# A change to a kernel

A Trainium2 kernel in raw Bass. Each change is traced through the code before it is run; then its result is given, and at the end why.

## The inputs

From the reference program:

~~~python
kernel_name = 'mk_vit_tower_postln_d4_tok_img1024_r4_c03c64'
~~~

The reference program's inputs, by name, type and shape:

~~~text
x: float32 [32, 3, 128, 128]
L0_tok_W: float32 [256, 768]
L0_tok_b: float32 [256]
L0_attn_qkv_w: float32 [768, 256]
L0_attn_q_norm_w: float32 [16]
L0_attn_q_norm_b: float32 [16]
L0_attn_k_norm_w: float32 [16]
L0_attn_k_norm_b: float32 [16]
L0_attn_proj_w: float32 [256, 256]
L0_attn_proj_b: float32 [256]
L0_ffn_norm_scale: float32 [256]
L0_ffn_w_router: float32 [8, 256]
L0_ffn_w_up: float32 [8, 1408, 256]
L0_ffn_w_down: float32 [8, 256, 704]
L1_attn_Wq: float32 [256, 256]
L1_attn_Wk: float32 [256, 256]
L1_attn_Wv: float32 [256, 256]
L1_attn_Wo: float32 [256, 256]
L1_attn_Wbet: float32 [256, 16]
L1_attn_Wf: float32 [256, 16]
L1_attn_norm_w: float32 [256]
L1_ffn_W_r: float32 [256, 256]
L1_ffn_W_k: float32 [256, 256]
L1_ffn_W_v: float32 [256, 256]
L1_ffn_mu_r: float32 [256]
L1_ffn_mu_k: float32 [256]
L2_attn_w_qkv: float32 [768, 256]
L2_attn_w_out: float32 [256, 256]
L2_ffn_controller: float32 [256, 16, 4]
L2_ffn_f1: float32 [256, 16, 4, 64]
L2_ffn_f2: float32 [16, 4, 64, 256]
L2_ffn_bias: float32 [16, 4, 64]
L3_attn_W: float32 [256, 256]
L3_attn_b: float32 [256]
L3_ffn_weight_int8: int8 [256, 256]
L3_ffn_weight_scale: float32 [256, 1]
L3_ffn_bias: float32 [256]
~~~

## The kernel

This version passes the check below. Parts that the changes do not touch are left out, as marked.

~~~python
from contextlib import ExitStack
import concourse.bass as bass
from concourse import mybir
ALU = mybir.AluOpType
ACT = mybir.ActivationFunctionType
AX = mybir.AxisListType
F32 = mybir.dt.float32
BF16 = mybir.dt.bfloat16
I32 = mybir.dt.int32
U32 = mybir.dt.uint32
I8 = mybir.dt.int8
P = 128
# ... lines 13 to 15 left out
TOK = 64
T = IMAGES * TOK // P
# ... lines 18 to 20 left out
HD = D // HEADS
# ... lines 22 to 26 left out
E = 8
# ... lines 28 to 36 left out
CG = 4
MAGIC = 12582912.0
class Tally:
    def __init__(self, eng, sem, turn=0, per=0):
        self.eng, self.sem, self.base, self.n = eng, sem, turn * per, 0
# ... lines 42 to 53 left out
class Sems:
    def __init__(self, nc, ctx, phase):
        self.nc, self.phase, self.made = nc, phase, {}
        ctx.callback(self.retire)
    def retire(self):
        self.nc.clear_and_free_semaphores(list(self.made.values()))
        self.nc.all_engine_barrier()
    def __call__(self, name):
        if name not in self.made:
            self.made[name] = self.nc.alloc_semaphore(f"{self.phase}_{name}")
        return self.made[name]
def kept(dve, dst, src):
    return dve.tensor_scalar(dst, src, 1.0, None, ALU.mult)
def transposes(pe, out, src, ident, chunks):
    for c in range(chunks):
        ins = pe.transpose(out[:, c, :], src[:, c * P:(c + 1) * P], ident)
    return ins
def attention_pe(pe, sem, turn, p, s, B, ident, ident_bf, mask, maskT, stage):
    v = turn * PAIR + p + 1
# ... lines 73 to 77 left out
    if stage in ("scores_a", "scores_b", "shifted_a", "shifted_b"):
        half = stage[-1] == "b"
# ... lines 80 to 84 left out
        first = stage.startswith("scores")
        rows = HD if first else HD + 1
        for k in range(2):
            r = 2 * half + k
            bank = B[2 * half + k].rearrange("p (c n) -> p c n", c=HC)
            pe.matmul(B[2 * half + k], ident_bf, mask if first else maskT, start=True, stop=False)
            for c in range(HC):
                a = s["qT"][SLOT * r:SLOT * r + rows, c, :]
                b = s["kT"][SLOT * r:SLOT * r + rows, c, :]
                ins = pe.matmul(bank[:, c, :], a if first else b, b if first else a,
                                start=False, stop=(c == HC - 1))
        ins.then_inc(sem("scores_made" if first else "shifted_made"), 1)
# ... lines 97 to 99 left out
    if stage == "pv":
        pe.wait_ge(sem("probs"), turn * 4 + 2 + p + 1)
# ... lines 102 to 116 left out
def attention_act(act, sem, turn, p, s, B, stage, scale):
    v = turn * PAIR + p + 1
# ... lines 119 to 126 left out
    if stage in ("exp_a", "exp_b"):
        half = stage == "exp_b"
        act.wait_ge(sem("shifted_made"), turn * 4 + 2 * half + p + 1)
        pt = s["PT"].rearrange("p (c r) n -> p r c n", r=HR)
        for k in range(2):
            r = 2 * half + k
# ... lines 133 to 140 left out
def attention_dve(dve, sem, turn, p, s, B, tally, stage):
    v = turn * PAIR + p + 1
    if stage == "max":
        neg = heads(s["q_ext"])[:, :, HD].rearrange("p (c r) -> p r c", r=HR)
        for half in range(2):
            dve.wait_ge(sem("scores_made"), turn * 4 + 2 * half + p + 1)
            for k in range(2):
                r = 2 * half + k
# ... lines 149 to 161 left out
def score_matmuls(pe, S, QT, KT, masks=None):
# ... lines 163 to 176 left out
        ins = pe.transpose(out[:, c * P:(c + 1) * P], probs[:, c * P:(c + 1) * P], ident)
# ... lines 178 to 202 left out
def vit_tower(nc, io, out):
    ctx = ExitStack()
    with ctx:
        def sb(name, shape, dt=F32, where=ctx):
            return where.enter_context(nc.sbuf_tensor(name, shape, dt))
        banks = ctx.enter_context(nc.psum_tensor("banks", [P, 8, 512], F32))
# ... lines 209 to 217 left out
        with nc.Block() as block:
            @block.sync
            def _(sp):
# ... lines 221 to 224 left out
            def _(dve):
# ... lines 226 to 237 left out
def rsqrt_pool(pool, sem_in, value, ap, half, sem_out):
    pool.wait_ge(sem_in, value)
    pool.tensor_tensor(ap, ap, half, ALU.pow).then_inc(sem_out, 1)
def embed_and_first_attention(nc, io, banks, H, ident, minus_half, scores_all, top, which, xn_rows, fetch_constants):
    with ExitStack() as ctx:
        def sb(name, shape, dt=F32):
            return ctx.enter_context(nc.sbuf_tensor(name, shape, dt))
        sem = Sems(nc, ctx, "a")
# ... lines 246 to 284 left out
        S = banks[:, 0:4, :]
# ... lines 286 to 300 left out
        first = [(w_tok, "tok_w"), (b_tok, "tok_b")]
# ... lines 302 to 304 left out
        def ticks(steps):
            for tick in range(T + 3):
                for lag, step in steps:
                    if 0 <= tick - lag < T:
                        step(tick - lag)
        with nc.Block() as block:
            @block.sync
            def _(sp):
# ... lines 313 to 315 left out
                for dst, name in first:
                    sp.dma_start(dst[:], io[name]).then_inc(sem("first_weights"), 16)
                load(0)
                for dst, name in second:
                    sp.dma_start(dst[:], io[name]).then_inc(sem("second_weights"), 16)
                load(1)
                for dst, name in third:
                    sp.dma_start(dst[:], io[name]).then_inc(sem("third_weights"), 16)
# ... lines 324 to 338 left out
            def _(pool):
# ... lines 340 to 351 left out
                ticks([(0, residual), (2, ln_rstd), (2, rms_rstd)])
            @block.tensor
            def _(pe):
# ... lines 355 to 368 left out
                def project(t):
                    pe.wait_ge(sem("oT_copied"), t + 1)
                    for c in range(DC):
                        ins = pe.matmul(PROJ, oT[:, c, :], w_proj[:, c, :], start=(c == 0), stop=(c == 1))
                    ins.then_inc(sem("projected"), 1)
# ... lines 374 to 386 left out
                def values(t):
                    if t >= 2:
                        pe.wait_ge(sem("added"), t - 1)
                    if t:
                        pe.wait_ge(sem("v_copied"), t)
                    value_matmuls(pe, V, hT, w_qkv[:, :, 2 * D:3 * D]).then_inc(sem("v_made"), 1)
# ... lines 393 to 422 left out
                pe.wait_ge(sem("first_weights"), 16 * len(first))
                pe.wait_ge(sem("third_weights"), 16 * len(third))
                pe.wait_ge(sem("k_cols"), 1)
                ticks([(0, embed), (2, turn_out), (0, turn_h), (2, project), (1, scores), (0, queries_keys), (0, values),
                       (3, turn_xn), (1, turn_p), (0, turn_qk), (3, route_scores), (1, attend)])
            @block.scalar
            def _(act):
# ... lines 430 to 437 left out
                def squares(t):
# ... lines 439 to 487 left out
                ticks([(2, copy_oT), (0, copy_hT), (0, squares), (1, exponent), (0, head_guess), (0, copy_v), (3, copy_xnT),
                       (1, copy_PT), (0, copy_qk), (2, rms)])
            @block.vector
            def _(dve):
# ... lines 492 to 597 left out
                dve.wait_ge(sem("first_weights"), 16 * len(first))
                dve.wait_ge(sem("third_weights"), 16 * len(third))
                ticks([(0, embedded), (2, add), (1, shift), (0, head_sums), (2, normed), (0, scale_heads), (1, copy_PT),
# ... lines 601 to 615 left out
def expert_layer(nc, ctx, sem, io, banks, ident, const, const_in, scores_all, top, which, gate, xn_rows, token_rows,
# ... lines 617 to 628 left out
    both = sb("both", [P, T, E], BF16)
# ... lines 630 to 634 left out
    need, ends, first = (sb(n, [P, E]) for n in ("need", "ends", "first"))
# ... lines 636 to 765 left out
    def scalar(act):
# ... lines 767 to 771 left out
        def gate_values(j):
# ... lines 773 to 776 left out
            act.activation(s[:, 0:4, :].rearrange("p c n -> p (c n)"), out[:, 0:4 * P], ACT.Silu)
            act.wait_ge(sem("tail_made"), j + 1)
            act.activation(s[:, 4, :], out[:, 4 * P:5 * P], ACT.Silu)
            act.activation(s[0:HLAST, 5, :], out[HLAST:P, 5 * P:6 * P], ACT.Silu).then_inc(sem("silu"), 1)
# ... lines 781 to 786 left out
        act.activation(named[:, 1, :, :], slot_hot[:, :, :], ACT.Copy, scale=const["lane"][:, 0:1]
# ... lines 788 to 797 left out
    def choose_slots(dve, tally):
# ... lines 799 to 823 left out
        tally.mark(dve.tensor_tensor(first[:, :], ends[:, :], need[:, :], ALU.subtract))
# ... lines 825 to 827 left out
        tally.mark(dve.tensor_scalar(first[:, :], first[:, :], float(P), None, ALU.mult))
# ... lines 829 to 834 left out
        tally.mark(dve.tensor_tensor(where[:, :, :], where[:, :, :], bcast(first[:, :], 1, T), ALU.add))
# ... lines 836 to 911 left out
def vit_rest(nc, io, banks, H, ident, ident_bf, minus_half, const, const_in, scores_all, top, which, gate, xn_rows,
             token_rows, spare):
    chains = {n: nc.dram_tensor(f"chains_{n}", (CG, P, HD * TOK), F32).ap() for n in "qkvo"}
    rates = nc.dram_tensor("rates", (CG, 2, IMAGES // CG, HEADS, TOK), F32).ap()
    inter = nc.dram_tensor("inter", (T * GPT, ME, D), F32).ap()
    with ExitStack() as ctx:
        def sb(name, shape, dt=F32):
            return ctx.enter_context(nc.sbuf_tensor(name, shape, dt))
        sem = Sems(nc, ctx, "f")
# ... lines 921 to 929 left out
        def load_o(sp, t):
            load_chains(sp, chains["o"], oTc, t, sem(f"o_in{t % SLOTS_IN}"))
# ... lines 932 to 949 left out
        with ExitStack() as work:
# ... lines 951 to 955 left out
                                       xn_rows, token_rows, lambda sp: [load(sp) for load in loads])
            delta = delta_layer(nc, work_sem, io, banks, H, ident, minus_half, token_rows, gate, chains, rates, front,
                                delta_chain_buffers(nc, work), experts["all_sent"],
                                [sem(f"stored_o{g}") for g in range(CG)], first_loads,
                                scale_w_o)
            loads.extend([delta["early_loads"], fetch_weights])
            with nc.Block() as block:
                @block.sync
                def _(sp):
                    experts["sync"](sp)
                    delta["sync"](sp)
                @block.gpsimd
                def _(pool):
                    clear(pool)
                    experts["gpsimd"](pool)
                    delta["gpsimd"](pool)
                @block.tensor
                def _(pe):
                    experts["tensor"](pe)
                    delta["tensor"](pe)
                @block.scalar
                def _(act):
                    experts["scalar"](act)
                    delta["scalar"](act)
                @block.vector
                def _(dve):
                    experts["vector"](dve)
                    delta["vector"](dve)
        perm_t = sb("perm_t", [P, T, P])
        sel = sb("sel", [P, DC, ME, T * GPT])
        f1 = [sb(f"f1_{g}", [P, ME // 4, DC, FE]) for g in range(EARLY)]
        f2 = [sb(f"f2_{g}", [2 * FE, ME // 8, D]) for g in range(EARLY)]
        f1.append(arena[:, 0:ME // 4 * DC * FE].rearrange("p (e c f) -> p e c f", c=DC, f=FE))
        f2.append(arena[:, ME // 4 * DC * FE:ME // 4 * DC * FE + ME // 8 * D].rearrange("p (e d) -> p e d", d=D))
        f_in = [sem(f"in{g}") for g in range(4)]
        def fetch_experts(sp):
            for g in range(EARLY):
                sp.dma_start(f1[g][:, :, :, :], io["f1"][g]).then_inc(f_in[g], 16)
                sp.dma_start(f2[g][:, :, :], io["f2"][g]).then_inc(f_in[g], 16)
        def next_o(sp, t):
            sp.wait_ge(sem(f"stored_o{2 * t // (IMAGES // CG)}"), 16)
            load_o(sp, t)
        middle_layers(nc, io, banks, H, ident, ident_bf, minus_half, keep, perm_t, sel, weights, next_o,
# ... lines 999 to 1006 stand in the diff
    ng = IMAGES // CG * TOK
    return {"w": sb("w_delta", [P, DC, 3 * D]), "w_rate": sb("w_rate", [P, DC, 2 * HEADS]), "ys": sb("ys", [P, YS, 2, D]),
            "stats": [sb(f"stats_d{p}", [P, 6]) for p in range(2)], "agg": sb("agg_d", [P, T, 2]),
            "shift": sb("shift_d", [P, T]),
            "xT": [sb(f"xT_d{p}", [P, DC, ng]) for p in range(2)], "made": sb("made", [P, 6, ng]),
            "rate_made": sb("rate_made", [2 * HEADS, ng])}
def delta_chain_buffers(nc, ctx):
    def sb(name, shape, dt=F32):
        return ctx.enter_context(nc.sbuf_tensor(name, shape, dt))
    b = {n: sb(f"chain_{n}", [P, CG, HD, TOK]) for n in "qkvo"}
    b.update({n: sb(n, [P, TOK, CG, HD]) for n in ("ka", "kb", "q_by_time")})
    b["rate"] = sb("rate", [P, CG, 2, TOK])
    b.update({n: sb(n, [P, CG, TOK]) for n in ("n2", "rn", "rn_tmp")})
    b["f"] = sb("f", [P, 2, 2, TOK])
    return b
def delta_layer(nc, sem, io, banks, H, ident, minus_half, token_rows, gate, chains, rates, front, chain, all_sent,
                stored_o, first_loads, prepare):
    IG = IMAGES // CG
    NT = IG * TOK // P
    w, w_rate, rate_made = (front[n] for n in ("w", "w_rate", "rate_made"))
    zeros = front["ys"][:, 0, :, :].rearrange("p k d -> p (k d)")
    stats, agg, shift, xT = (front[n] for n in ("stats", "agg", "shift", "xT"))
    ys = [front["ys"][:, p, :, :] for p in range(YS)]
    made_all = front["made"]
    made = [made_all[:, m, :] for m in range(6)]
    q, k, v, o = (chain[n] for n in "qkvo")
    ka, kb, qt = (chain[n] for n in ("ka", "kb", "q_by_time"))
    rate, n2, rn, tmp, f = (chain[n] for n in ("rate", "n2", "rn", "rn_tmp", "f"))
    states = "p n m -> p (n m)"
    def by_state(ap):
# ... lines 1037 to 1044 stand in the diff
    S = [state(0), state(2)]
    o_sum = banks[:, 5, 0:CG * HD].rearrange("p (g v) -> p g v", g=CG)
    small = banks[:, 4, :].rearrange("p (n g v) -> p n g v", g=CG, v=HD)
    read, u = small[:, 0, :, :], small[:, 1, :, :]
# ... lines 1049 to 1055 stand in the diff
        return banks[:, t % 2, 0:D].rearrange("p (c n) -> p c n", c=DC)
    def rate_bank():
        return banks[0:2 * HEADS, 1, :]
    def ticks(steps, last):
        for tick in range(last):
# ... lines 1061 to 1066 stand in the diff
    def sync(sp):
        def load_rows(t):
            sp.dma_start(ys[t % YS][:, :, :], token_rows[0:2 * T * P, :]
                         .rearrange("(k t p) d -> t p k d", k=2, p=P)[t]).then_inc(sem(f"ys{t % YS}"), 16)
# ... lines 1071 to 1114 stand in the diff
    def tensor(pe):
        def turn(t):
            if t >= 2:
                pe.wait_ge(sem("xT_copied"), t - 1)
            if t % NT == 1 and t > NT:
                pe.wait_ge(sem("rate_made"), t // NT)
            pe.wait_ge(sem("ln_done"), t + 1)
# ... lines 1122 to 1127 stand in the diff
                    for c in range(DC):
                        ins = pe.matmul(banks[:, 2 + m, :], w[:, c, m * P:(m + 1) * P], xT[g % 2][:, c, :],
# ... lines 1130 to 1153 stand in the diff
        def add_outer(t):
            for h in range(2):
                pe.wait_ge(sem(f"faded{h}"), t + 1)
                pe.wait_ge(sem(f"outer_made{h}"), t + 1)
                pe.matmul(S[(t + 1) % 2][:, halves[h], :, :], ident[:, :], outer[:, halves[h], :, :], start=False,
                          stop=True, skip_group_check=True).then_inc(sem(f"state{h}"), 1)
        def sum_folded(t):
            pe.wait_ge(sem("qs_folded"), 2 * t + 2)
            if t:
                pe.wait_ge(sem("o_made"), t)
# ... lines 1164 to 1178 stand in the diff
        pe.wait_ge(sem("made1"), CG)
        for b in (1, 0):
            for h in range(2):
                ins = pe.matmul(banks[:, 2 * b + h, :], ident[:, :], zeros, start=True, stop=True)
                if b == 0:
                    ins.then_inc(sem(f"state{h}"), 1)
        for t in range(TOK):
# ... lines 1186 to 1194 stand in the diff
            act.wait_ge(sem("ln_shift"), t + 1)
            act.activation(H[:, t, :], H[:, t, :], ACT.Identity, bias=shift[:, t:t + 1],
                           scale=agg[:, t, 1:2]).then_inc(sem("ln_done"), 1)
        def copy_xT(t):
            act.wait_ge(sem("xT_made"), t + 1)
            g, i = t // NT, t % NT
            if g >= 2 and i == 0:
                act.wait_ge(sem("sums5"), g - 1)
            act.copy(xT[g % 2][:, :, i * P:(i + 1) * P], turned_bank(t)).then_inc(sem("xT_copied"), 1)
        def made_of(first, func):
            def step(g):
                for m in (first, first + 1):
                    act.wait_ge(sem(f"sums{m}"), g + 1)
                    if g:
                        act.wait_ge(sem(f"stored{m}"), 16 * g)
                    act.activation(made[m][:, :], banks[:, 2 + m, :], func).then_inc(sem(f"made{m}"), 1)
            return step
        def rates_of(g):
            act.wait_ge(sem("rate_sums"), g + 1)
            if g:
                act.wait_ge(sem("rate_stored"), 32 * g)
            act.activation(rate_made[:, :], rate_bank(), ACT.Tanh, scale=0.5).then_inc(sem("rate_made"), 1)
        def square_keys(g):
            act.wait_ge(sem(f"chain_k{g}"), 16)
            act.square(o[:, g, :, :], k[:, g, :, :]).then_inc(sem("k_squared"), 1)
        def turn_queries(g):
            act.wait_ge(sem(f"chain_q{g}"), 16)
            act.copy(qt[:, :, g, :].rearrange("p t d -> p d t"), q[:, g, :, :]).then_inc(sem("q_turned"), 1)
        def copy_out(n, h):
            if n > 2:
                act.wait_ge(sem("qs_made"), n - 2)
            act.copy(Sc[n % 2][:, halves[h], :, :], S[n % 2][:, halves[h], :, :]).then_inc(sem("state_copied"), 1)
        def store_out(t):
            act.wait_ge(sem("o_folded"), t + 1)
            act.copy(o[:, :, :, t], o_sum).then_inc(sem("o_made"), 1)
        def square_out(n):
            act.wait_ge(sem("o_made"), CUTS[n + 1])
            if n:
# ... lines 1233 to 1241 stand in the diff
                act.wait_ge(sem(f"prod_made{h}"), t + 1)
                if t >= 2:
                    act.wait_ge(sem("state_copied"), 2 * t - 3 + h)
                for g in (2 * h, 2 * h + 1):
                    ins = act.activation(S[(t + 1) % 2][:, g, :, :].rearrange("p v k -> p (v k)"),
                                         S[t % 2][:, g, :, :].rearrange("p v k -> p (v k)"), ACT.Copy,
                                         scale=rate[:, g, 1, t:t + 1])
                ins.then_inc(sem(f"faded{h}"), 1)
                if t:
# ... lines 1251 to 1257 stand in the diff
        store_out(TOK - 2)
        act.wait_ge(sem("o_made"), TOK - 1)
        act.wait_ge(sem("last_o"), 1)
        act.square(last_squares, o[:, :, :, CUTS[-1]:TOK]).then_inc(sem("last_squared"), 1)
        act.wait_ge(sem("on_x"), 1)
        act.activation(rn[:, :, :], n2[:, :, :], ACT.Ln).then_inc(sem("on_log"), 1)
        act.wait_ge(sem("on_log"), 1)
        act.activation(rn[:, :, :], rn[:, :, :], ACT.Exp, scale=-0.5).then_inc(sem("on_guess"), 1)
        first_loads(act)
    def vector(dve):
        once = Tally(dve, sem("dve_once"))
        def collect(t):
            p, x = t % 2, H[:, t, :]
            dve.wait_ge(sem(f"ys{t % YS}"), 16 * (t // YS) + 16)
            dve.scalar_tensor_tensor(out=x, in0=ys[t % YS][:, 0, :], scalar=gate[:, 0, t:t + 1],
                                     in1=x, op0=ALU.mult, op1=ALU.add).then_inc(sem("half_added"), 1)
            dve.wait_ge(sem("half_added"), t + 1)
            dve.scalar_tensor_tensor(out=x, in0=ys[t % YS][:, 1, :], scalar=gate[:, 1, t:t + 1],
                                     in1=x, op0=ALU.mult, op1=ALU.add).then_inc(sem("added"), 1)
            dve.wait_ge(sem("added"), t + 1)
            dve.bn_stats(stats[p][:, :], x).then_inc(sem("ln_stats"), 1)
            dve.wait_ge(sem("ln_stats"), t + 1)
            dve.bn_aggr(agg[:, t, :], stats[p][:, :]).then_inc(sem("ln_agg"), 1)
            dve.wait_ge(sem("ln_agg"), t + 1)
            dve.tensor_scalar(agg[:, t, 1:2], agg[:, t, 1:2], 0.25e-5, None, ALU.add).then_inc(sem("ln_var"), 1)
        def newton(x, y, z):
            once.mark(dve.tensor_tensor(z, y, y, ALU.mult))
            once.settle()
            once.mark(dve.scalar_tensor_tensor(out=z, in0=z, scalar=-0.5, in1=x, op0=ALU.mult, op1=ALU.mult))
            once.settle()
            once.mark(dve.scalar_tensor_tensor(out=y, in0=z, scalar=1.5, in1=y, op0=ALU.add, op1=ALU.mult))
            once.settle()
        def sum_keys(g):
            dve.wait_ge(sem("k_squared"), g + 1)
            once.mark(dve.tensor_reduce(n2[:, g, :], o[:, g, :, :].rearrange("p d t -> p t d"), AX.X, ALU.add))
            once.settle()
            once.mark(dve.tensor_scalar(n2[:, g, :], n2[:, g, :], 1e-12, None, ALU.add))
            once.settle()
            x, y = n2[:, g, :].bitcast(I32), rn[:, g, :].bitcast(I32)
            once.mark(dve.tensor_scalar(y, x, 1, None, ALU.logical_shift_right))
            once.settle()
            once.mark(dve.tensor_scalar(y, y, -1.0, float(0x5F3759DF), ALU.mult, ALU.add))
            once.settle()
            for _ in range(3):
                newton(n2[:, g, :], rn[:, g, :], tmp[:, g, :])
        def scale_keys(g):
            dve.wait_ge(sem(f"rates{g}"), 32)
            once.mark(dve.tensor_scalar(rate[:, g, 1, :], rate[:, g, 1, :], 0.5, 0.5, ALU.mult, ALU.add))
            once.settle()
            once.mark(dve.tensor_tensor(f[:, 0, g % 2, :], rn[:, g, :], rate[:, g, 1, :], ALU.mult))
            once.settle()
            if g >= 2:
                dve.wait_ge(sem("kb_made"), g - 1)
            dve.scalar_tensor_tensor(out=f[:, 1, g % 2, :], in0=rate[:, g, 0, :], scalar=1.0, in1=rn[:, g, :],
                                     op0=ALU.add, op1=ALU.mult).then_inc(sem("kb_scale"), 1)
            once.mark(dve.tensor_tensor(ka[:, :, g, :].rearrange("p t d -> p d t"), k[:, g, :, :],
                                        bcast(f[:, 0, g % 2, :], 1, HD), ALU.mult))
        def mean_square(n):
            dve.wait_ge(sem("o_summed"), n + 1)
            once.mark(dve.tensor_scalar(n2[:, :, CUTS[n]:CUTS[n + 1]], o_n2(n), 1.0 / HD, 1e-6, ALU.mult, ALU.add))
        for t in range(T):
            collect(t)
        for g in range(CG):
            sum_keys(g)
            scale_keys(g)
        once.settle()
        for m in range(6):
            dve.wait_ge(sem(f"stored{m}"), 16 * CG)
        dve.wait_ge(sem("kb_made"), CG)
        dve.wait_ge(sem("q_turned"), CG)
        for g in range(CG):
            dve.wait_ge(sem(f"chain_v{g}"), 16)
        for t in range(TOK):
            now = slice(t, t + 1)
            for h in range(2):
                at = halves[h]
                dve.wait_ge(sem(f"state{h}"), t + 1)
                dve.tensor_tensor(prod[:, at, :, :], S[t % 2][:, at, :, :], bcast(ka[:, t, at, :], 2, HD),
                                  ALU.mult).then_inc(sem(f"prod_made{h}"), 1)
                dve.wait_ge(sem(f"prod_made{h}"), t + 1)
                dve.tensor_reduce(read[:, at, :], prod[:, at, :, :], AX.X, ALU.add
                                  ).then_inc(sem(f"read_made{h}"), 1)
                dve.wait_ge(sem(f"read_made{h}"), t + 1)
                dve.tensor_tensor(u[:, at, :], v[:, at, :, now].rearrange("p g d o -> p g (d o)"),
                                  read[:, at, :], ALU.subtract).then_inc(sem(f"u_made{h}"), 1)
# ... lines 1343 to 1349 stand in the diff
            dve.wait_ge(sem(f"state{h}"), TOK + 1)
# ... lines 1351 to 1357 stand in the diff
        once.settle()
        dve.tensor_scalar(ends, ends, 1.0 / HD, 1e-6, ALU.mult, ALU.add).then_inc(sem("on_x"), 1)
        dve.wait_ge(sem("on_guess"), 1)
        newton(n2[:, :, :], rn[:, :, :], tmp[:, :, :])
        for g in range(CG):
            dve.tensor_tensor(o[:, g, :, :], o[:, g, :, :], bcast(rn[:, g, :], 1, HD), ALU.mult
                              ).then_inc(sem(f"normed_o{g}"), 1)
    def gpsimd(pool):
        def rstd(t):
            pool.wait_ge(sem("ln_var"), t + 1)
            pool.tensor_tensor(agg[:, t, 1:2], agg[:, t, 1:2], minus_half[:, 0:1], ALU.pow
                               ).then_inc(sem("ln_rstd"), 1)
            pool.wait_ge(sem("ln_rstd"), t + 1)
            pool.tensor_scalar(shift[:, t:t + 1], agg[:, t, 0:1], agg[:, t, 1:2], -1.0, ALU.mult, ALU.mult
                               ).then_inc(sem("ln_shift"), 1)
        def scale_keys(g):
            pool.wait_ge(sem("kb_scale"), g + 1)
            pool.tensor_tensor(kb[:, :, g, :].rearrange("p t d -> p d t"), k[:, g, :, :],
                               bcast(f[:, 1, g % 2, :], 1, HD), ALU.mult).then_inc(sem("kb_made"), 1)
        for t in range(T):
            rstd(t)
# ... lines 1379 to 1385 stand in the diff
            if t > 1:
                pool.wait_ge(sem("o_folded"), t - 1)
            qs = products[t % 2]
            pool.tensor_tensor(qs[:, :, :, :], Sc[(t + 1) % 2][:, :, :, :], bcast(qt[:, t, :, :], 2, HD),
                               ALU.mult).then_inc(sem("qs_made"), 1)
            pool.wait_ge(sem("qs_made"), t + 1)
            for i, n in enumerate((8, 4)):
                pool.tensor_tensor(qs[:, :, :, 0:n], qs[:, :, :, 0:n], qs[:, :, :, n:2 * n],
                                   ALU.add).then_inc(sem("qs_folded"), 1)
                pool.wait_ge(sem("qs_folded"), 2 * t + i + 1)
    return {"early_loads": early_loads, "sync": sync, "tensor": tensor, "scalar": scalar, "vector": vector,
            "gpsimd": gpsimd}
ARENA = 4620
def middle_weights(arena):
    sizes = [("delta_o_w", DC * D), ("mix_r_w", DC * D), ("mix_k_w", DC * D), ("mix_v_w", DC * D),
             ("qkv2_w", DC * 3 * D), ("out2_w", DC * D), ("control", DC * P), ("mask_image", KEYS), ("tie", P),
             ("mix_mu", 2 * DC), ("in_quad", 4), ("delta_norm_w", DC), ("parity", 2)]
    views, at = {}, 0
    for name, n in sizes:
        views[name] = arena[:, at:at + n]
        at += n
    assert at == ARENA
    for name in ("delta_o_w", "mix_r_w", "mix_k_w", "mix_v_w", "qkv2_w", "out2_w", "control", "mix_mu"):
        views[name] = views[name].rearrange("p (c n) -> p c n", c=DC)
    views["mask_image"] = views["mask_image"].bitcast(BF16)
    return views
SLOTS_IN = 3
def middle_buffers(later_res):
    flat = [r[:, :, :].rearrange("p n d -> p (n d)") for r in later_res]
    n = 2 * CHUNKS * 2 * VW
    VB = [flat[p][:, 0:n].rearrange("p (i c e x) -> p i c e x", i=2, c=CHUNKS, e=2) for p in range(2)]
    x1T = flat[2][:, 0:DC * 2 * (TOK + 1)].rearrange("p (c i t) -> p c i t", c=DC, i=2)
    n = 4 * D - DC * P
    oTc = [flat[p][:, n:].rearrange("p (c n) -> p c n", c=DC) for p in range(3)]
    return VB, x1T, oTc
def load_chains(sp, o_chains, oTc, t, landed):
    images = o_chains.rearrange("g (b c h) (d t) -> (g b) c (h d) t", c=DC, h=HEADS // DC, d=HD)
    for i in range(2):
        sp.dma_start(oTc[t % SLOTS_IN][:, :, i * TOK:(i + 1) * TOK],
                     images[t * 2 + i, :, :, :].rearrange("c f t -> f c t")).then_inc(landed, 16)
def middle_layers(nc, io, banks, H, ident, ident_bf, minus_half, keep, perm_t, sel, weights, next_o, o_in, fetch_more):
    with ExitStack() as ctx:
        def sb(name, shape, dt=F32):
            return ctx.enter_context(nc.sbuf_tensor(name, shape, dt))
        sem = Sems(nc, ctx, "b")
# ... lines 1431 to 1458 left out
        S = banks[:, 0:4, :]
# ... lines 1460 to 1477 left out
        def ticks(steps):
            for tick in range(T + 5):
                for lag, step in steps:
                    if 0 <= tick - lag < T:
                        step(tick - lag)
        with nc.Block() as block:
            @block.sync
            def _(sp):
# ... lines 1486 to 1491 left out
            def _(pool):
# ... lines 1493 to 1505 left out
                def rstd(n):
                    def step(t):
                        pool.wait_ge(sem(f"ln{n}_var"), t + 1)
                        pool.tensor_tensor(agg[n][:, 1:2], agg[n][:, 1:2], minus_half[:, 0:1], ALU.pow
                                           ).then_inc(sem(f"ln{n}_rstd"), 1)
                    return step
                ticks([(1, difference), (4, rstd(2)), (0, rstd(0)), (1, k_square), (1, rstd(1))])
            @block.tensor
            def _(pe):
# ... lines 1515 to 1599 left out
                def values(t):
                    if t >= 2:
                        pe.wait_ge(sem("spread"), t - 1)
                    value_matmuls(pe, V, x2T, w_qkv[:, :, 2 * D:3 * D]).then_inc(sem("v_made"), 1)
                def project(t):
                    pe.wait_ge(sem("oT_copied"), t + 1)
                    if t + 2 < T:
                        pe.wait_ge(sem("gated"), t + 3)
                    for c in range(DC):
                        ins = pe.matmul(OUTP, oT[:, c, :], w_out[:, c, :], start=(c == 0), stop=(c == 1))
                    ins.then_inc(sem("projected"), 1)
                ticks([(1, turn_x1), (3, scores), (0, delta_out), (2, turn_x2), (1, receptance_key), (4, turn_x3),
                       (4, logit), (5, select), (3, turn_p), (1, key_value), (3, attend), (4, turn_perm),
                       (2, queries_keys), (3, turn_out), (2, values), (3, project)])
            @block.scalar
            def _(act):
# ... lines 1616 to 1653 left out
                def copy_qk(t):
# ... lines 1655 to 1658 left out
                    for e in range(2):
                        ins = act.activation(KT[:, :, :, e, :].rearrange("p c i k -> p (c i) k"),
                                             QKT[:, D:2 * D].rearrange("p (c k) -> p c k", k=TOK), ACT.Copy,
# ... lines 1662 to 1677 left out
                ticks([(1, copy_x1T), (2, copy_x2T), (1, gates), (4, copy_x3T), (3, exponent), (5, store_selected),
# ... lines 1679 to 1681 left out
            def _(dve):
# ... lines 1683 to 1690 left out
                def normed(n, dst, r, t):
                    dve.wait_ge(sem(f"ln{n}_rstd"), t + 1)
                    dve.tensor_scalar(dst, r[:, :], agg[n][:, 0:1], agg[n][:, 1:2], ALU.subtract, ALU.mult
# ... lines 1694 to 1770 left out
                ticks([(4, add_out), (1, mix), (4, normed_out), (3, shift), (0, add_delta), (4, permutation),
                       (3, copy_PT), (0, normed_delta), (1, add_mixed), (3, divide), (4, spread_perm),
                       (1, normed_mixed)])
def last_layers(nc, io, banks, H, ident, ident_bf, minus_half, sel, perm_t, f1, f2, f_in, inter, res, spare):
    with ExitStack() as ctx:
        def sb(name, shape, dt=F32):
            return ctx.enter_context(nc.sbuf_tensor(name, shape, dt))
        sem = Sems(nc, ctx, "z")
# ... lines 1779 to 1825 left out
        def ticks(steps, last):
            for tick in range(T + last):
                for lag, step in steps:
                    if 0 <= tick - lag < T:
                        step(tick - lag)
        with nc.Block() as block:
            @block.sync
            def _(sp):
# ... lines 1834 to 1836 left out
                for dst, name in weights:
                    sp.dma_start(dst[:], io[name]).then_inc(sem("weights"), 16)
                for q in range(QUADS):
                    sp.wait_ge(sem("res_low"), q + 1)
                    sp.wait_ge(sem("res_high"), q + 1)
                    sp.dma_start(inter[:, 4 * q:4 * q + 4, :], res[q % 3][:, :, :]).then_inc(sem(f"stored{q % 3}"), 16)
                for p in range(3):
                    sp.wait_ge(sem(f"stored{p}"), 16 * len(range(p, QUADS, 3)))
# ... lines 1845 to 1855 left out
            def _(pe):
# ... lines 1857 to 1891 left out
                def turn_x(t):
                    pe.wait_ge(sem("ln1_done"), t + 1)
                    if t >= 2:
                        pe.wait_ge(sem("xT_copied"), t - 1)
                    transposes(pe, halves(turned_bank(t)), x[t % 4], ident[:, :], DC).then_inc(sem("xT_made"), 1)
                def lam_logits(t):
                    pe.wait_ge(sem("xT_copied"), t + 1)
# ... lines 1899 to 1940 left out
                ticks([(2, turn_y), (0, turn_x), (0, one_ahead(mix_back)), (0, lam_logits)], 2)
# ... lines 1942 to 1944 left out
                ticks([(0, turn_q), (1, turn_v), (0, int_sums)], 1)
            @block.scalar
            def _(act):
# ... lines 1948 to 1955 left out
                def copy_high(q):
                    act.wait_ge(sem("expert_out"), q + 1)
                    if q >= 3:
                        act.wait_ge(sem(f"stored{q % 3}"), stored_before(q))
# ... lines 1960 to 1962 left out
                def normed(n, dst, r, t):
                    act.wait_ge(sem(f"ln{n}_shift"), t + 1)
                    act.activation(dst, r[t % 2][:, :], ACT.Identity, bias=shift[n][t % 2][:, :],
# ... lines 1966 to 1970 left out
                def copy_xT(t):
# ... lines 1972 to 1974 left out
                    act.copy(flat(xT[t % 2]), turned_bank(t)).then_inc(sem("xT_copied"), 1)
# ... lines 1976 to 2009 left out
                ticks([(0, first_norm), (0, copy_xT), (2, second_norm), (0, gate)], 2)
                act.wait_ge(sem("scaled"), 1)
                ticks([(0, copy_qT), (0, dequantize), (2, third_norm)], 2)
            @block.gpsimd
            def _(pool):
                def rstd(n):
                    def step(t):
                        pool.wait_ge(sem(f"ln{n}_var"), t + 1)
                        pool.tensor_tensor(agg[n][t % 2][:, 1:2], agg[n][t % 2][:, 1:2], minus_half[:, 0:1], ALU.pow
                                           ).then_inc(sem(f"ln{n}_rstd"), 1)
                        pool.wait_ge(sem(f"ln{n}_rstd"), t + 1)
                        if t >= 2:
                            pool.wait_ge(sem(f"ln{n}_done"), t - 1)
                        pool.tensor_scalar(shift[n][t % 2][:, :], agg[n][t % 2][:, 0:1], agg[n][t % 2][:, 1:2], -1.0,
                                           ALU.mult, ALU.mult).then_inc(sem(f"ln{n}_shift"), 1)
                    return step
# ... lines 2026 to 2034 left out
                ticks([(0, rstd(1)), (2, rstd(2))], 2)
                ticks([(0, clamp), (2, rstd(3))], 2)
            @block.vector
            def _(dve):
                def copy_low(q):
                    dve.wait_ge(sem("expert_out"), q + 1)
                    if q >= 3:
                        dve.wait_ge(sem(f"stored{q % 3}"), stored_before(q))
# ... lines 2043 to 2066 left out
                def scan(t):
                    dve.wait_ge(sem("lam"), t + 1)
                    dve.wait_ge(sem("xT_copied"), t + 1)
# ... lines 2070 to 2099 left out
                ticks([(0, add_back), (2, add_scanned), (1, scan), (4, row_largest)], 4)
# ... lines 2101 to 2113 left out
                ticks([(0, quantize), (2, add_int)], 2)
BACKS = 3
def one_ahead(step):
    def next_step(t):
        if t + 1 < T:
            step(t + 1)
    return next_step
def laid_out_more(inputs, a, rows, wide, tok):
# ... lines 2122 to 2136 left out
    qkv = a("L0_attn_qkv_w").T
    qkv = np.concatenate([qkv[:, 0:2 * D], qkv[:, 2 * D:][:, by_parity]], 1)
# ... lines 2139 to 2141 left out
    later = np.where(tok[:TOK, None] < tok[None, :TOK], np.float32(-1e30), np.float32(0))
# ... lines 2143 to 2145 left out
    return {
        "qkv_w": rows(qkv),
# ... lines 2148 to 2176 left out
        "mask_image": np.tile(later, (2, 4)).astype(np.dtype("bfloat16")),
# ... lines 2178 to 2236 left out
~~~

## The check

Each version is built for the chip and then run in the instruction-level simulator with its race detector on. The run must end, and the outputs must be finite and agree with the reference within bounds. A version can fail by a data race, a semaphore race, a deadlock, NaN or inf, wrong values, a read of memory that it has not written, or a refusal by the build. The simulator fills memory that was never written with NaN and refuses most reads of bytes that still belong to an earlier tile.

## Change 1, to the kernel above

~~~diff
--- before.py
+++ after.py
@@ -999,8 +999,10 @@
                       [sem(f"o_in{p}") for p in range(SLOTS_IN)], fetch_experts)
         last_layers(nc, io, banks, H, ident, ident_bf, minus_half, sel, perm_t, f1, f2, f_in, inter, res_x, spare)
 YS = 4
-CUTS = (0, 16, 32, 48, 56)
+CUTS = (0, 18, 36, 54)
+CHUNKS_O = len(CUTS) - 1
 LAST = TOK - CUTS[-1]
+SUM_PARTS = ((0, 6), (6, 11), (11, HD))
 def delta_front_buffers(nc, ctx):
     def sb(name, shape, dt=F32):
         return ctx.enter_context(nc.sbuf_tensor(name, shape, dt))
@@ -1037,8 +1039,8 @@
         return ap.rearrange("p (g v k) -> p g v k", g=CG, v=HD)
     Sc = [by_state(xT[i][:, :, :].rearrange(states)) for i in range(2)]
     prod, outer = (by_state(made_all[:, 2 * i:2 * i + 2, :].rearrange(states)) for i in range(2))
-    squares = w[:, :, :].rearrange("p c n -> p (c n)")[:, 0:HD * 64].rearrange("p (d n) -> p d n", d=HD)
-    last_squares = made_all[:, 4, :].rearrange("p (g d t) -> p g d t", g=CG, t=LAST)
+    squares = w[:, :, :].rearrange("p c n -> p (c n)")[:, 0:HD * CG * CUTS[1]].rearrange("p (d n) -> p d n", d=HD)
+    last_squares = made_all[:, 4:6, :].rearrange(states)[:, 0:CG * HD * LAST].rearrange("p (g d t) -> p g d t", g=CG, t=LAST)
     products = [by_state(front["ys"][:, 2 * i:2 * i + 2, :, :].rearrange("p n k d -> p (n k d)")) for i in range(2)]
     def state(b):
         return banks[:, b:b + 2, :].rearrange("p b (g v k) -> p (b g) v k", v=HD, k=HD)
@@ -1049,7 +1051,7 @@
     halves = [slice(2 * h, 2 * h + 2) for h in range(2)]
     outs = [chains[n].rearrange("g (b h) (d t) -> g h d b t", h=HEADS, d=HD) for n in "qkv"]
     def o_n2(n):
-        return banks[:, 6 + n // 3, CG * CUTS[n]:CG * CUTS[n + 1]].rearrange("p (g t) -> p g t", g=CG)
+        return banks[:, 6 + n // 2, CG * CUTS[n]:CG * CUTS[n + 1]].rearrange("p (g t) -> p g t", g=CG)
     def chunk_squares(n):
         return squares[:, :, 0:CG * (CUTS[n + 1] - CUTS[n])]
     def turned_bank(t):
@@ -1061,6 +1063,16 @@
             for lag, per, count, step in steps:
                 if tick >= lag and (tick - lag) % per == 0 and (tick - lag) // per < count:
                     step((tick - lag) // per)
+    def store_made(queue, g, m):
+        queue.wait_ge(sem(f"made{m}"), g + 1)
+        half = m % 2
+        queue.dma_start(outs[m // 2][g, half * 8:half * 8 + 8, :, :, :].rearrange("h d b t -> (h d) b t"),
+                        made[m][:, :].rearrange("p (b t) -> p b t", t=TOK)).then_inc(sem(f"stored{m}"), 16)
+    def load_chain(queue, g, n, dst):
+        for m in range(2):
+            queue.wait_ge(sem(f"stored{2 * 'qkv'.index(n) + m}"), 16 * g + 16)
+        queue.dma_start(dst[:, g, :, :].rearrange("p d t -> p (d t)"), chains[n][g]
+                        ).then_inc(sem(f"chain_{n}{g}"), 16)
     def early_loads(sp):
         sp.dma_start(w[:, :, :], io["delta_w"]).then_inc(sem("weights"), 16)
         sp.dma_start(w_rate[:, :, :], io["rate_w"]).then_inc(sem("weights"), 16)
@@ -1071,44 +1083,26 @@
         def next_rows(t):
             sp.wait_ge(sem("added"), t + 1)
             load_rows(t + YS)
-        def store_made(g, m):
-            sp.wait_ge(sem(f"made{m}"), g + 1)
-            half = m % 2
-            sp.dma_start(outs[m // 2][g, half * 8:half * 8 + 8, :, :, :].rearrange("h d b t -> (h d) b t"),
-                         made[m][:, :].rearrange("p (b t) -> p b t", t=TOK)).then_inc(sem(f"stored{m}"), 16)
-        def load_chain(g, n, dst):
-            for m in range(2):
-                sp.wait_ge(sem(f"stored{2 * 'qkv'.index(n) + m}"), 16 * g + 16)
-            sp.dma_start(dst[:, g, :, :].rearrange("p d t -> p (d t)"), chains[n][g]
-                         ).then_inc(sem(f"chain_{n}{g}"), 16)
-        def keys(g):
+        def send_keys(g):
+            store_made(sp, g, 2)
+            store_made(sp, g, 3)
             sp.wait_ge(sem("rate_made"), g + 1)
             for kind in range(2):
                 sp.dma_start(rates[g, kind, :, :, :].rearrange("b h t -> h b t"),
                              rate_made[kind * HEADS:(kind + 1) * HEADS, :].rearrange("h (b t) -> h b t", t=TOK)
                              ).then_inc(sem("rate_stored"), 16)
-            store_made(g, 2)
-            store_made(g, 3)
-        def queries(g):
-            load_chain(g, "k", k)
-            store_made(g, 0)
-            store_made(g, 1)
+            load_chain(sp, g, "k", k)
             sp.wait_ge(sem("rate_stored"), 32 * g + 32)
             for kind in range(2):
                 sp.dma_start(rate[:, g, kind, :], rates[g, kind, :, :, :].rearrange("b h t -> (b h) t")
                              ).then_inc(sem(f"rates{g}"), 16)
-        def values(g):
-            load_chain(g, "q", q)
-            store_made(g, 4)
-            store_made(g, 5)
-        def last_load(g):
-            load_chain(g, "v", v)
         all_sent(sp)
         for t in range(YS):
             load_rows(t)
         for t in range(T - YS):
             next_rows(t)
-        ticks([(0, 4, CG, keys), (1, 4, CG, queries), (2, 4, CG, values), (3, 4, CG, last_load)], T)
+        for g in range(CG):
+            send_keys(g)
         for g in range(CG):
             sp.wait_ge(sem(f"normed_o{g}"), 1)
             sp.dma_start(chains["o"][g], o[:, g, :, :].rearrange("p d t -> p (d t)")).then_inc(stored_o[g], 16)
@@ -1122,6 +1116,7 @@
             transposes(pe, turned_bank(t), H[:, t, :], ident[:, :], DC).then_inc(sem("xT_made"), 1)
         def project(first):
             def step(g):
+                pe.wait_ge(sem("xT_copied"), NT * g + NT)
                 for m in (first, first + 1):
                     if g:
                         pe.wait_ge(sem(f"made{m}"), g)
@@ -1130,24 +1125,25 @@
                                         start=(c == 0), stop=(c == 1))
                     ins.then_inc(sem(f"sums{m}"), 1)
             return step
-        def project_half(half):
+        def project_half(half, pieces):
             at = slice(half * NT // 2 * P, (half + 1) * NT // 2 * P)
             pe.wait_ge(sem("xT_copied"), (half + 1) * NT // 2)
-            for m in (2, 3, 0, 1, 4, 5):
+            for m in pieces:
                 for c in range(DC):
                     ins = pe.matmul(banks[:, 2 + m, at], w[:, c, m * P:(m + 1) * P], xT[0][:, c, at],
                                     start=(c == 0), stop=(c == 1), skip_group_check=True)
                 if half:
                     ins.then_inc(sem(f"sums{m}"), 1)
-        def later(step):
-            def after_first(g):
+        def first_half(_):
+            project_half(0, (2, 3, 4, 5, 0, 1))
+        def second_half(first):
+            def step(g):
                 if g:
-                    step(g)
-            return after_first
-        def first_halves(half):
-            project_half(half)
+                    project(first)(g)
+                else:
+                    project_half(1, (first, first + 1))
+            return step
         def rate_sums(g):
-            pe.wait_ge(sem("xT_copied"), NT * g + NT)
             for c in range(DC):
                 ins = pe.matmul(rate_bank(), w_rate[:, c, :], xT[g % 2][:, c, :], start=(c == 0), stop=(c == 1))
             ins.then_inc(sem("rate_sums"), 1)
@@ -1164,15 +1160,17 @@
             for n in range(4):
                 ins = pe.matmul(o_sum, ident[:, :], products[t % 2][:, :, :, n], start=(n == 0), stop=(n == 3))
             ins.then_inc(sem("o_folded"), 1)
-        def sum_squares(n):
-            pe.wait_ge(sem("o_squared"), n + 1)
-            for d in range(HD):
+        def sum_squares(n, part):
+            if part == 0:
+                pe.wait_ge(sem("o_squared"), n + 1)
+            for d in range(*SUM_PARTS[part]):
                 ins = pe.matmul(o_n2(n), ident[:, :], chunk_squares(n)[:, d, :]
                                 .rearrange("p (g t) -> p g t", g=CG), start=(d == 0), stop=(d == HD - 1))
-            ins.then_inc(sem("o_summed"), 1)
+            if part == len(SUM_PARTS) - 1:
+                ins.then_inc(sem("o_summed"), 1)
         pe.wait_ge(sem("weights"), 32)
-        ticks([(1, 1, T, turn), (3, 2, 2, first_halves), (5, 4, CG, rate_sums), (5, 4, CG, later(project(2))),
-               (6, 4, CG, later(project(0))), (7, 4, CG, later(project(4)))], T + 4)
+        ticks([(1, 1, T, turn), (3, 1, 1, first_half), (5, 4, CG, second_half(2)), (5, 4, CG, rate_sums),
+               (6, 4, CG, second_half(4)), (7, 4, CG, second_half(0))], T + 4)
         pe.wait_ge(sem("zeroed"), 1)
         pe.wait_ge(sem("rate_made"), CG)
         pe.wait_ge(sem("made0"), CG)
@@ -1186,9 +1184,9 @@
             add_outer(t)
             if t >= 2:
                 sum_folded(t - 2)
-            for n in range(4):
-                if t == CUTS[n + 1] + 6:
-                    sum_squares(n)
+            for n in range(CHUNKS_O):
+                if 0 <= t - CUTS[n + 1] - 6 < len(SUM_PARTS):
+                    sum_squares(n, t - CUTS[n + 1] - 6)
         sum_folded(TOK - 2)
     def scalar(act):
         def norm(t):
@@ -1233,9 +1231,9 @@
                 act.wait_ge(sem("o_summed"), n)
             act.square(chunk_squares(n).rearrange("p d (g t) -> p g d t", g=CG),
                        o[:, :, :, CUTS[n]:CUTS[n + 1]]).then_inc(sem("o_squared"), 1)
-        ticks([(0, 1, T, norm), (1, 1, T, copy_xT), (5, 4, CG, rates_of), (5, 4, CG, made_of(2, ACT.Silu)),
-               (6, 4, CG, made_of(0, ACT.Silu)), (7, 4, CG, made_of(4, ACT.Copy)), (7, 4, CG, square_keys),
-               (8, 4, CG, turn_queries)], T + 5)
+        ticks([(0, 1, T, norm), (1, 1, T, copy_xT), (5, 4, CG, made_of(2, ACT.Silu)), (5, 4, CG, rates_of),
+               (6, 4, CG, made_of(4, ACT.Copy)), (7, 4, CG, made_of(0, ACT.Silu)), (9, 4, CG, square_keys),
+               (12, 4, CG, turn_queries)], T + 9)
         act.preload_act_table_set("natural_log_exp_and_others")
         for t in range(TOK):
             for h in range(2):
@@ -1251,7 +1249,7 @@
                     copy_out(t, h)
             if t >= 3:
                 store_out(t - 3)
-            for n in range(4):
+            for n in range(CHUNKS_O):
                 if t == CUTS[n + 1] + 4:
                     square_out(n)
         store_out(TOK - 3)
@@ -1343,7 +1341,7 @@
                 dve.wait_ge(sem(f"u_made{h}"), t + 1)
                 dve.tensor_tensor(outer[:, at, :, :], bcast(kb[:, t, at, :], 2, HD), bcast(u[:, at, :], 3, HD),
                                   ALU.mult).then_inc(sem(f"outer_made{h}"), 1)
-        for n in range(3):
+        for n in range(CHUNKS_O - 1):
             mean_square(n)
         last = TOK - 1
         for h in range(2):
@@ -1351,7 +1349,7 @@
         once.mark(dve.tensor_tensor(prod[:, :, :, :], S[TOK % 2], bcast(qt[:, last, :, :], 2, HD), ALU.mult))
         once.settle()
         dve.tensor_reduce(o[:, :, :, last], prod[:, :, :, :], AX.X, ALU.add).then_inc(sem("last_o"), 1)
-        mean_square(3)
+        mean_square(CHUNKS_O - 1)
         dve.wait_ge(sem("last_squared"), 1)
         ends = n2[:, :, CUTS[-1]:TOK]
         once.mark(dve.tensor_reduce(ends, last_squares.rearrange("p g d t -> p g t d"), AX.X, ALU.add))
@@ -1379,7 +1377,13 @@
         pool.memset(zeros, 0.0).then_inc(sem("zeroed"), 1)
         prepare(pool)
         for g in range(CG):
-            scale_keys(g)
+            for m in (4, 5, 0, 1):
+                store_made(pool, g, m)
+            if g:
+                scale_keys(g - 1)
+            load_chain(pool, g, "v", v)
+            load_chain(pool, g, "q", q)
+        scale_keys(CG - 1)
         pool.wait_ge(sem("q_turned"), CG)
         for t in range(TOK - 1):
             pool.wait_ge(sem("state_copied"), 2 * t + 2)
~~~

### Trace

1. Hunks in order.
- CUTS becomes (0,18,36,54), so LAST = 10 and CHUNKS_O = 3; SUM_PARTS is new.
- `squares` takes HD*CG*18 floats of `w`; `last_squares` spans made[4] and made[5].
- `o_n2` uses bank 6 + n // 2.
- `store_made` and `load_chain` take a queue; SP keeps rates, k stores and k loads, while Pool takes m = 4,5,0,1 and the v and q loads.
- PE: the first half projects at tick 3, the second half piecewise; each `project` step waits on xT_copied; order becomes k, v, q. `sum_squares` is split in three parts.
- ACT: made_of order becomes k, rates, v, q; square_keys has lag 9 and turn_queries lag 12, over T + 9 ticks.
- DVE: loop counts change.
- Pool: stores, loads and scale_keys are interleaved.

2. Sizes. HD is 16: SUM_PARTS ends at HD, the fold is 8, 4 and then four matmuls, and HD*TOK = 1024 = 2 banks. CG = 4. `squares` needs 16*72 = 1152 floats. `w` is [P, DC, 3*D]; six 128-row pieces give 3*D = 768, so D = 256, DC = 2 and `w` holds 1536. It fits. `last_squares` needs 4*16*10 = 640 of the 1024 floats in made_all[:, 4:6], since ng = 16/4... must follow from IMAGES.

3. ng. made[m] is written from a whole bank, banks[:, 2 + m, :] of 512, so ng = 512, IG = 8, IMAGES = 32, T = 16 and NT = 4. Thus 4:6 flattened is 1024 contiguous floats, and 640 fit. `prod` and `outer` use made 0..3, so there is no overlap with `last_squares`.

4. o_n2 banks. n=0: bank 6, columns 0:72. n=1: bank 6, columns 72:144. n=2: bank 7, columns 144:216. Before, n=0,1,2 shared bank 6 and n=3 used bank 7. mean_square(0) and (1) read bank 6 after the t loop; does PE write bank 6 or 7 then? The last part of n=2 is at t = 54+6+2 = 62, before 64. All parts therefore run. DVE's mean_square(2) waits o_summed >= 3. mean_square(0) waits o_summed >= 1 while reading bank 6, but it sits after the DVE t loop. The last loop wait, state{h} >= 64, is incremented by add_outer(62); on PE, parts for n=1 ran at t=42..44, well before. The part at t=62 follows add_outer(62) but writes bank 7. No same-bank meeting exists with bank 6.

5. start flags in sum_squares. d=0 with start=True clears the bits of bank 6 for n=1 at t=42. n=0 finished at t=24..26, so nothing is still accumulating. Between the parts of one group, PE does matmuls into S banks 0..3 and o_sum bank 5, and DVE writes bank 4. None uses start in bank 6. The Trainium skill's PSUM page says first_mm clears only its own bank, so the split group survives.

6. square_out(n) at t = CUTS[n+1]+4 on ACT: t = 22, 40, 58. It waits o_made >= CUTS[n+1]. store_out(t-3) at t=22 gives o_made = 20 >= 18. For n=1 it waits o_summed >= 1, from PE t=26 against ACT t=40; fine. n=2 at 58 waits o_summed 2 from PE t=44. PE part 0 waits o_squared at t=24, 42, 60, after ACT's t=22, 40, 58. PE at t=24 waits on ACT's end of t=22, while ACT t=22 needs o_made 18 and prod at t=22, already supplied. No cycle. `squares` overlays `w`: the last w reader is the projections of group 3, ordered by made0..5 and the start of the chain. square_out's own predecessor waits include prod_made and thus state. PE zeroing waits for made0 and made1 of the last group, which ACT makes last; it closes.

7. last_squares overlays made[4] and made[5]. ACT writes it at the end. Stores of made4 and made5 must have finished: DVE waits `stored{m}` >= 16*CG for all six before the t loop, and ACT waits prod_made. Does made[5] have other overlay use? The printed lines show prod and outer on 0..3 only. Ordered.

8. PE tick order. Does the first half cover its data? xT_copied >= 2 at tick 3: turn has lag 1, so tick 3 has just issued turn(2). turn(2) waits xT_copied >= 1. project_half(0) waits 2, from ACT copy_xT(1) at ACT tick 2. Fine. turn(t) uses banks 0 and 1. At tick 5, turn(4) is issued before second_half(2)(0): `if t % NT == 1 and t > NT` concerns t=5, so rate_made >= 1 is awaited at tick 6. rate_sums(0) is issued at tick 5 after second_half(2), into bank 1. turn(3) is also in bank 1 and must be copied: rate_sums no longer waits xT_copied itself, but second_half(2) directly before it waits 4 for g=0 (project_half(1): (1+1)*4//2 = 4), and project(2)(g) waits 4g+4. Good.

9. Does bank 1 collide at rate_sums? turn(4) uses bank 0 with ACT copy_xT(4). xT_copied >= 4 means turn(3) was read. turn(5) waits rate_made 1. ACT's rates_of(0) at tick 5 comes after made_of(2)(0). ACT tick 5: norm(5), copy_xT(4), made_of(2)(0), rates_of(0). All but norm(5) need PE tick 5. ACT tick 6 copy_xT(5) needs PE turn(5) at tick 6, which needs rate_made 1 from ACT tick 5. No cycle.

10. First group's half accumulations. first_half writes banks 2..7, columns 0:256, start/stop per group; the second half writes columns 256:512 with start=True, clearing the whole bank's bits but not data. c=0 with start overwrites and c=1 adds; first-half data are complete. sums{m} increments only in the second half: order (2,3) tick 5, (4,5) tick 6, (0,1) tick 7. ACT reads banks 4,5 after sums2,3, while PE at tick 6 writes banks 6,7. At tick 7 PE writes banks 2,3, unread until sums0. Fine.

11. For g >= 1, project(first)(g) waits made{m} >= g before overwriting bank 2+m. ACT made_of(0)(g-1) at tick 7+4(g-1). Fine. Does xT reuse hold? copy_xT(8), g=2, i=0, waits sums5 >= g-1 = 1 before writing xT[0]. Before the change, m=5 was the last projection of a group. Now the order is 2,3 / 4,5 / 0,1, and sums5 precedes matmuls 0 and 1 by a tick. Is the read of xT[0] by m=0,1 of group 0 ordered before copy_xT(8)? copy_xT(8) runs at ACT tick 9, before it ACT at tick 7 ran made_of(0)(0), which waited sums0 >= 1 and sums1 >= 1. ACT's earlier waits cover it. For t=12, g=3: tick 13, after made_of(0)(1) at tick 11, which waited sums1 >= 2. Ordered. PE turn(8) at tick 9 also follows.

12. ACT made[m] overwrites wait stored{m} >= 16g. made_of(4)(1) at ACT tick 10 waits stored4 >= 16, which Pool's store_made(0,4) supplies. Pool runs rstd(t) for all T first, and only then the g loop. rstd(15) waits ln_var 16 from DVE collect(15). norm(t) on ACT needs ln_shift from Pool rstd(t), so rstd must progress: rstd needs DVE collect only. DVE collect(t) needs ys loads by SP and `added`; SP's next_rows all precede send_keys. collect operates on H and does not wait ACT. So rstd completes for all t without ACT reaching tick 10. Then memset `zeros`, in ys slot 0: its wait lies in the hidden lines before it, probably unchanged. Then `prepare(pool)`, whose body is scale_w_o, not printed; it preceded scale_keys already.

13. Is prepare dependent on later things? scale_w_o's wait is left out; it concerns weights loaded by another route. If prepare waited on loads made by ACT's end, the earlier version would deadlock too, since scale_keys came after it and feeds kb_made, DVE and then ACT. It therefore does not depend on ACT's end. Could it depend on work between, such as DVE made later, e.g. k stores? It could not wait for anything behind Pool's scale_keys. A wait on SP's or ACT's middle work is conceivable: before, ACT's ticks ran without Pool's work after `rstd`; now ACT made_of(4)(1) needs Pool. The deciding lines are left out, and its name suggests a weight scaled by a norm weight, independent of this phase.

14. Pool loop by hand. g=0: store 4, 5 (made4, made5 >= 1, ACT tick 6), store 0, 1 (made0, 1 >= 1, tick 7), load v (stored4, 5 >= 16), load q (stored0, 1 >= 16). g=1: store 4, 5 after made4 >= 2, ACT tick 10, which needs stored4 >= 16: already issued. Then stores 0, 1 for tick 11. Then scale_keys(0): waits kb_scale >= 1 from DVE scale_keys(0), which needs rates0 = 32 and sum_keys(0) needing k_squared >= 1, ACT square_keys(0) at tick 9. Does ACT square_keys(0) wait chain_k0, from SP send_keys(0)? SP needs made2, made3, rate_made 1 (ACT tick 5). Good.

15. g=2 on Pool: stores after ACT ticks 14 and 15; ACT tick 12 turn_queries(0) waits chain_q0, loaded by Pool at g=0. ACT tick 13: square_keys(1) waits chain_k1 from SP; SP send_keys(1) needs made2, 3 >= 2 and rate_made 2 (tick 9). ACT made_of(2)(1) at tick 9 waits stored2 >= 16, SP store in send_keys(0). Good. Pool at g=1 end loads q1 after scale_keys(0), needed by ACT tick 16. scale_keys(0) needs tick 9 only. Pool g=2: scale_keys(1) needs square_keys(1) at tick 13; q2 needed at tick 20. Pool g=3: stores after ticks 18 and 19, scale_keys(2) needs tick 17, loads q3 for tick 24. Last: scale_keys(3), needing square_keys(3) at tick 21. ACT range T + 9 = 25 ticks, 0..24: turn_queries(3) at 12+12 = 24 is included.

16. DVE scale_keys(g) for g >= 2 waits kb_made >= g-1: g=2 needs Pool scale_keys(0), in Pool g=1; g=3 needs scale_keys(1), in Pool g=2. Pool's scale_keys(2) needs kb_scale 3, from DVE g=2. No cycle. f slot g%2 is preserved.

17. rate_made buffer: rates_of(1) at tick 9 waits rate_stored >= 32, from SP send_keys(0), which waits made2, made3, rate_made 1 only. SP then blocks in load_chain k on stored2, 3, self-supplied. Good. rate_stored is a DMA semaphore with both increments waited at 32; send_keys(g+1) issues after waiting 32g+32. stored{m}: each g's store follows ACT's made wait for the former, so no two are in flight together.

18. Is `o` a race? square_keys(g) writes o[:, g], read by sum_keys(g); store_out later waits the t loop. Unchanged. Does any buffer loaded earlier than before alias another of this layer? v, q, k chain buffers are separate tensors of delta_chain_buffers. qt likewise.

19. `Sc` overlays xT and `products` overlay ys. copy_out writes Sc from t=2 or so, after state, which PE zeroes after waiting made0 >= CG and made1 >= CG. The tail of that list is printed as `made0`, `made1`. PE's zero matmul at banks 0..3 overwrites banks whose readers are copy_xT, rates_of (rate_made CG), made0..made1. Are bank 4 (m=2) and bank 5 (m=3) guarded? DVE writes bank 4 after stored{m} 16*CG. o_sum in bank 5 is later. made1 is last on ACT, so all bank reads are over.

20. Pool-queue DMA legality. store_made from Pool is plain float copies through SWDGE, allowed. The DMA page warns descriptor generation stalls under DVE port locks, a matter of time only. Descriptor carveout: store of made: (h d) by (b t), runs of 64 floats, 128*8 = 1024 pieces; load is 128 rows of 4 KiB. Both are modest. load reads DRAM `chains` after waiting stored semaphores in full. For the v load, both pieces are waited.

21. DVE reads v with chain_v{g} >= 16 for all g, issued by Pool in each g. Pool's `scale_keys(CG - 1)` comes after the loads. DVE waits kb_made CG = 4 and q_turned 4 (ACT). Pool's q_turned wait stays. The final loop waits state_copied and the rest as before.

22. End: mean_square(2) covers n2 columns 36:54; ends covers 54:64. Columns are complete. Does n2's `once.settle()` follow? The lines `mean_square(CHUNKS_O - 1)` and later `once.settle()` before on_x are printed. square_out(2) at ACT t=58 needs o_made 54: store_out(55) gives 56. last_squares reads o[54:64] after o_made 63 and last_o. PSUM bank 7 columns 144:216 are read after o_summed 3.

23. Weighing: no fault has been found. The riskiest change is xT reuse, with sums5 no longer last; `act.wait_ge(sem(f"sums{m}"), g + 1)` for m=0,1 two ticks earlier on ACT closes it. Second is Pool's new place in the feedback path; its hand-run advances, with `prepare` unseen. A pass is forecast, with a residual risk of deadlock or a race.

Verdict before the run: it passes the check (chance of passing: 77 in 100).

### Result

The version passed the check.

## Why change 1 passed

A near version failed with a data race:

~~~text
PsumBankConflict: PSUM bank conflict (core 0): DVE READ(banks) and the earlier PE WRITE(banks) both use PSUM bank 6, partitions 0-31, and nothing orders them: the earlier instruction is PE instruction #2879 and engine DVE is only synchronized with PE instructions through #2870.
Prior Instruction I-7725 :  PE Matmult out=[dt.float32@banks_set+3216:[[4096, 128], [1, 72]]] in=[dt.float32@w_delta_set+1080:[[1536, 128], [1, 72]], dt.float32@ident_set:[[128, 128], [1, 128]]] start_tensor_calc=False stop_tensor_calc=True tile_size=(128, 128) tile_position=(0, 0)  update:S[m_o_summed]++1
[cut]
~~~

From that version to this one:

~~~diff
--- before.py
+++ after.py
@@ -1052,5 +1052,5 @@
     outs = [chains[n].rearrange("g (b h) (d t) -> g h d b t", h=HEADS, d=HD) for n in "qkv"]
     def o_n2(n):
-        return banks[:, 6, CG * CUTS[n]:CG * CUTS[n + 1]].rearrange("p (g t) -> p g t", g=CG)
+        return banks[:, 6 + n // 2, CG * CUTS[n]:CG * CUTS[n + 1]].rearrange("p (g t) -> p g t", g=CG)
     def chunk_squares(n):
         return squares[:, :, 0:CG * (CUTS[n + 1] - CUTS[n])]
~~~

The weak spot is the end of the DVE recurrence. The code's order is the rule: `mean_square(0)` and `mean_square(1)` follow the loop, whose last wait on PE is `state{h}` >= 64, met by `add_outer(62)`. They also wait `o_summed` >= 1 and >= 2, counts raised at PE t = 26 and 44. On PE, however, `sum_folded(60)` and the last part of `sum_squares(2, ...)` come after `add_outer(62)`, and DVE waits past them only after those two reads, first at `state{h}` >= `TOK + 1`.

`6 + n // 2` puts chunks 0 and 1 in bank 6 and chunk 2 in bank 7, so those early reads never meet that write. The skill's PSUM page lets no two engines touch one bank and quadrant at once, even at disjoint columns.

The near version kept all chunks in bank 6. Its message names a write at `banks_set+3216` = 6*512 + 144, which is chunk 2, and `w_delta_set+1080` = 15*72, its last matmul. DVE is synchronized through #2870; four fold matmuls and five square matmuls later is #2879. The message does not name the reading instruction; it is likely `mean_square(0)`. The kernel before the change was protected the same way: `6 + n // 3` put only its last chunk in bank 7.

On a chip. No chip run of this version is shown, and a pass in the simulator leaves that open.

The trace in hindsight. The forecast was right. Step 4 decided it: it found that the last part at t = 62 follows `add_outer(62)` "but writes bank 7", which is exactly what the near version lacked.

Step 19 is false where it says `Sc` is written "from t=2 or so": the printed `if t:` before `copy_out(t, h)` starts it at t = 1; the conclusion stands. Step 12 is false where it puts a wait for the memset of `zeros` in hidden lines: by the diff's line numbers the memset directly follows the `rstd(t)` loop and has no wait of its own, and `rstd(15)`'s wait for `ln_var` >= 16 orders it after every `collect`.

Step 13 guessed at the unseen body of `prepare`. The pass settles, for the simulator, that Pool's new order does not deadlock. Step 23 ranked xT reuse and Pool's place above the bank split, though the split was the edge that broke nearby.

To carry over. When the number of chunks summed into PSUM changes, recompute which bank each chunk takes, and check that a chunk read before the last one's completion wait shares no bank with that last one, unless something else orders that read and the last one's writes.
